# Batched cross-attention with residual, high/low split float32r matmuls

A Trainium2 kernel in raw Bass, and a series of changes to it. Each change is traced through the code, then its result is given.

For each of eight batches the kernel projects q, k and v, forms scores and a softmax over 1024 keys, transposes the probabilities and multiplies them with v, then adds the v bias and `x1`. Operands are split into a rounded float32r part and a remainder, so each product is a sum of matmuls; scalar makes the high parts, while vector and gpsimd make the low parts. Sync loads and stores, tensor runs the matmuls and transposes, and each engine runs a written-out opening and a `Fori` over seven batches, followed on all but gpsimd by a last batch. `acc_ps`, `s_ps` and `t_ps` have two slots each, and `probs` holds four of the eight 128-row score tiles at a time. Ordering between engines is by counting semaphores, whose thresholds in the batches are computed from the batch and tile index.

## The reference

~~~python
import numpy as np
import jax
import jax.numpy as jnp
def _softmax(x, axis=-1):
    return jax.nn.softmax(x, axis=axis)
def _gelu(x):
    return jax.nn.gelu(x, approximate=True)
def _silu(x):
    return jax.nn.silu(x)
def _sigmoid(x):
    return jax.nn.sigmoid(x)
def _layernorm(x, axis=-1, eps=1e-05):
    m = jnp.mean(x, axis=axis, keepdims=True)
    v = jnp.var(x, axis=axis, keepdims=True)
    return (x - m) / jnp.sqrt(v + eps)
def _scatter_add(tgt, idx, src, axis=0):
    return tgt.at[idx].add(src)
def _segment_sum(src, seg, n):
    return jax.ops.segment_sum(src, seg, n)
kernel_name = 'mk_xattn_seq_d1_seqx_r2_d3dc25'
def setup_inputs(seed: int=0):
    np.random.seed(seed)
    _w = jnp.asarray
    def _rec_inputs():
        import jax
        import jax.numpy as jnp
        _rk = jax.random.key(seed)
        x = -0.0003929 + 0.9999 * jax.random.normal(jax.random.fold_in(_rk, 1), (8, 512, 1024), jnp.float32)
        _lenS = 512 - jax.random.randint(jax.random.fold_in(_rk, 7), (8,), 0, max(1, 512 // 4) + 1, jnp.int32)
        _lenS2 = 512 - jax.random.randint(jax.random.fold_in(_rk, 8), (8,), 0, max(1, 512 // 4) + 1, jnp.int32)
        _ctx_2048P = jax.random.normal(jax.random.fold_in(_rk, 11), (8, 16, 1024), jnp.float32)
        _ctx_2048c = jax.random.dirichlet(jax.random.fold_in(_rk, 511), 0.3 * jnp.ones((16,), jnp.float32), (8, 512))
        _ctx_2048t = jnp.einsum('bsk,bkd->bsd', _ctx_2048c, _ctx_2048P)
        _ctx_2048t = _ctx_2048t * jax.lax.rsqrt(jnp.mean(jnp.square(_ctx_2048t)) + 1e-12) * 0.953939
        ctx_2048 = 2.81802e-05 + 1.00001 * (_ctx_2048t + 0.3 * jax.random.normal(jax.random.fold_in(_rk, 611), (8, 512, 1024), jnp.float32))
        return (x, ctx_2048)
    x, ctx_2048 = _rec_inputs()
    def _L0_xattn_setup():
        import jax, jax.numpy as jnp
        import numpy as np
        B, C1, C2, N = (8, 512, 512, 1024)
        D = C2 // 8
        key = jax.random.key(seed)
        ks = jax.random.split(key, 8)
        s1 = 1.0 / np.sqrt(C1)
        s2 = 1.0 / np.sqrt(C2)
        return {'x1': jax.random.normal(ks[0], (B, C1, N), jnp.float32), 'x2': jax.random.normal(ks[1], (B, C2, N), jnp.float32), 'Wq': jax.random.uniform(ks[2], (D, C1), jnp.float32, -s1, s1), 'bq': jax.random.uniform(ks[3], (D,), jnp.float32, -s1, s1), 'Wk': jax.random.uniform(ks[4], (D, C2), jnp.float32, -s2, s2), 'bk': jax.random.uniform(ks[5], (D,), jnp.float32, -s2, s2), 'Wv': jax.random.uniform(ks[6], (C1, C2), jnp.float32, -s2, s2), 'bv': jax.random.uniform(ks[7], (C1,), jnp.float32, -s2, s2)}
    _L0_xattn_all = _L0_xattn_setup()
    _L0_xattn_in = {k: v for k, v in _L0_xattn_all.items() if k in ('Wq', 'bq', 'Wk', 'bk', 'Wv', 'bv')}
    del _L0_xattn_all
    return {'x': x, 'ctx_2048': ctx_2048, 'L0_xattn_Wq': _L0_xattn_in['Wq'], 'L0_xattn_bq': _L0_xattn_in['bq'], 'L0_xattn_Wk': _L0_xattn_in['Wk'], 'L0_xattn_bk': _L0_xattn_in['bk'], 'L0_xattn_Wv': _L0_xattn_in['Wv'], 'L0_xattn_bv': _L0_xattn_in['bv']}
def reference(x, ctx_2048, L0_xattn_Wq, L0_xattn_bq, L0_xattn_Wk, L0_xattn_bk, L0_xattn_Wv, L0_xattn_bv):
    import jax
    import jax.numpy as jnp
    def _L0_xattn_ref(x1, x2, Wq, bq, Wk, bk, Wv, bv):
        import jax, jax.numpy as jnp
        import numpy as np
        B, C1, C2, N = (8, 512, 512, 1024)
        D = C2 // 8
        q = jnp.einsum('bcn,dc->bnd', x1, Wq) + bq
        k = jnp.einsum('bcn,dc->bdn', x2, Wk) + bk[:, None]
        v = jnp.einsum('bcn,dc->bdn', x2, Wv) + bv[:, None]
        attn = jax.nn.softmax(jnp.einsum('bnd,bdm->bnm', q, k), axis=2)
        attn_out = jnp.einsum('bcm,bnm->bcn', v, attn)
        return attn_out + x1
    x = _L0_xattn_ref(x, ctx_2048, L0_xattn_Wq, L0_xattn_bq, L0_xattn_Wk, L0_xattn_bk, L0_xattn_Wv, L0_xattn_bv)
    return x
_drawn_inputs = setup_inputs
def setup_inputs(seed=0):
    import zlib
    import numpy as np
    out = dict(_drawn_inputs(seed))
    spreads = {}
    factors = {'L0_xattn_bq': 2.746, 'L0_xattn_bk': 8.0}
    for name, (base, spread) in spreads.items():
        noise = np.random.default_rng([zlib.crc32(name.encode()), seed]).standard_normal(out[name].shape)
        drawn = base * np.exp(spread * noise) if base else spread * noise
        out[name] = jnp.asarray(drawn.astype(out[name].dtype))
    for name, factor in factors.items():
        out[name] = (out[name] * factor).astype(out[name].dtype)
    return out
~~~

## The kernel

This version passes the check below.

~~~python
from contextlib import ExitStack
import concourse.bass as bass
from concourse import mybir
F32 = mybir.dt.float32
F32R = mybir.dt.float32r
ACT = mybir.ActivationFunctionType
ALU = mybir.AluOpType
AX_X = mybir.AxisListType.X
B, C, N, D = 8, 512, 1024, 64
P = 128
KT = C // P
CT = C // P
MT = N // P
HALVES = 2
NH = N // HALVES
NT = NH // P
ST = HALVES * NT
OG = HALVES * CT
ACC = MT + OG
OUTS = 4
FREE = 2
def build(nc, x1_d, x2_d, wq_d, bq_d, wk_d, bk_d, wv_d, bv_d, out_d):
    with ExitStack() as ctx:
        def sb(name, shape, dt):
            return ctx.enter_context(nc.sbuf_tensor(name, shape, dt))
        def psum(name, shape):
            return ctx.enter_context(nc.psum_tensor(name, shape, F32))
        def sem(name):
            return ctx.enter_context(nc.semaphore(name))
        x1 = sb("x1", [P, 2 * KT * N], F32)
        x2 = sb("x2", [P, 2, N], F32)
        xs_hi = sb("xs_hi", [P, KT, N], F32R)
        xs_lo = sb("xs_lo", [P, KT, N], F32R)
        vt_hi = sb("vt_hi", [P, MT, C], F32R)
        vt_lo = sb("vt_lo", [P, MT, C], F32R)
        probs = sb("probs", [P, NT, N], F32)
        pt_hi = sb("pt_hi", [P, MT, NH], F32R)
        pt_lo = sb("pt_lo", [P, MT, NH], F32R)
        q_st = sb("q_st", [P, N], F32R)
        k_hh = sb("k_hh", [P, N], F32R)
        k_ll = sb("k_ll", [P, N], F32R)
        cross = sb("cross", [D, N], F32)
        full = sb("full", [D, N], F32)
        o_sb = sb("o_sb", [P, OUTS, NH], F32)
        wv_hi = sb("wv_hi", [P, KT, C], F32R)
        wv_lo = sb("wv_lo", [P, KT, C], F32R)
        wq_s = sb("wq_s", [P, KT, P], F32R)
        wk_s = sb("wk_s", [P, KT, P], F32R)
        ident = sb("ident", [P, P], F32)
        bias_q = sb("bias_q", [D, 1], F32)
        bias_k = sb("bias_k", [D, 1], F32)
        bias_v = sb("bias_v", [P, CT], F32)
        negmax = sb("negmax", [P, ST], F32)
        rowsum = sb("rowsum", [P, ST], F32)
        inv = sb("inv", [P, ST], F32)
        wv_raw = probs[:, 0:2, :].rearrange("p a (k c) -> p (a k) c", c=C)
        wq_raw = probs[:, 2, 0:KT * D].rearrange("p (k d) -> p k d", d=D)
        wk_raw = probs[:, 2, KT * D:2 * KT * D].rearrange("p (k d) -> p k d", d=D)
        x0_hi = pt_hi[:].rearrange("p (k a) n -> p k (a n)", k=KT)
        x0_lo = pt_lo[:].rearrange("p (k a) n -> p k (a n)", k=KT)
        acc_ps = psum("acc_ps", [P, 2, NH])
        s_ps = psum("s_ps", [P, 2, 2, NH])
        t_ps = psum("t_ps", [P, 2, NH])
        s_wk = sem("s_wk")
        s_wq = sem("s_wq")
        s_wv = [sem(f"s_wv_{k}") for k in range(KT)]
        s_x20 = [sem(f"s_x20_{k}") for k in range(KT)]
        s_x1 = [sem(f"s_x1_{k}") for k in range(KT)]
        s_x2 = [sem(f"s_x2_{i}") for i in range(2)]
        s_out = [sem(f"s_out_{i}") for i in range(OUTS)]
        s_id0 = sem("s_id0")
        s_id = sem("s_id")
        s_wkhi = sem("s_wkhi")
        s_wklo = sem("s_wklo")
        s_wqhi = sem("s_wqhi")
        s_wqlo = sem("s_wqlo")
        s_wvhi = sem("s_wvhi")
        s_wvlo = sem("s_wvlo")
        s_x1hi = sem("s_x1hi")
        s_x1lo_e = sem("s_x1lo_e")
        s_x1lo_o = sem("s_x1lo_o")
        s_x2hi = sem("s_x2hi")
        s_x2lo = sem("s_x2lo")
        s_q = sem("s_q")
        s_k = sem("s_k")
        s_qcross = sem("s_qcross")
        s_kcross = sem("s_kcross")
        s_qsum = sem("s_qsum")
        s_ksum = sem("s_ksum")
        s_qhi = sem("s_qhi")
        s_qlo = sem("s_qlo")
        s_khi = sem("s_khi")
        s_klo = sem("s_klo")
        s_s = sem("s_s")
        s_max = sem("s_max")
        s_exp = sem("s_exp")
        s_inv = sem("s_inv")
        s_norm = sem("s_norm")
        s_t = sem("s_t")
        s_thi = sem("s_thi")
        s_tlo = sem("s_tlo")
        s_v = sem("s_v")
        s_vhi = sem("s_vhi")
        s_o = sem("s_o")
        s_acc = sem("s_acc")
        block = ctx.enter_context(nc.Block())
        def x1_tile(b, k, lo=0, n=N):
            at = (b % 2) * (KT * N) + (k * N + lo)
            return x1[:, bass.ds(at, n)]
        def x2_raw0(k):
            return x1_tile(1, k)
        @block.sync
        def _(sp):
            def load_x2(b, k):
                sp.dma_start(x2[:, k % 2, :], x2_d[b, k * P:(k + 1) * P, :]).then_inc(s_x2[k % 2], 16)
            def store(b, h, c):
                g = h * CT + c
                sp.wait_ge(s_acc, b * ACC + FREE + MT + g + 1)
                sp.dma_start(out_d[b, c * P:(c + 1) * P, h * NH:(h + 1) * NH],
                             o_sb[:, g % OUTS, :]).then_inc(s_out[g % OUTS], 16)
            def batch(b, last):
                if not last:
                    nb = b + 1
                    sp.wait_ge(s_acc, b * ACC + FREE)
                    sp.wait_ge(s_x1hi, b * KT + KT)
                    sp.wait_ge(s_x2lo, b * KT + KT)
                    for k in range(KT):
                        sp.dma_start(x1_tile(nb, k),
                                     x1_d[nb, k * P:(k + 1) * P, :]).then_inc(s_x1[k], 16)
                    for k in range(2):
                        load_x2(nb, k)
                for h in range(HALVES):
                    for c in range(CT):
                        store(b, h, c)
                        if not last and h == 0 and c in (1, 2):
                            sp.wait_ge(s_x2lo, b * KT + KT + c)
                            load_x2(nb, 1 + c)
            sp.dma_start(wk_raw, wk_d.rearrange("(k p) d -> p k d", p=P)).then_inc(s_wk, 16)
            for k in range(KT):
                rows = slice(k * P, (k + 1) * P)
                sp.dma_start(x2_raw0(k), x2_d[0, rows, :]).then_inc(s_x20[k], 16)
                sp.dma_start(wv_raw[:, k, :], wv_d[rows, :]).then_inc(s_wv[k], 16)
                if k == 0:
                    sp.dma_start(bias_k[:], bk_d.rearrange("(d a) -> d a", a=1)).then_inc(s_wk, 16)
            for k in range(KT):
                sp.dma_start(x1_tile(0, k), x1_d[0, k * P:(k + 1) * P, :]).then_inc(s_x1[k], 16)
                if k == 0:
                    sp.dma_start(wq_raw, wq_d.rearrange("(k p) d -> p k d", p=P)).then_inc(s_wq, 16)
                    sp.dma_start(bias_q[:], bq_d.rearrange("(d a) -> d a", a=1)).then_inc(s_wq, 16)
                    sp.dma_start(bias_v[:], bv_d.rearrange("(p c) -> p c", p=P)).then_inc(s_wq, 16)
            with sp.Fori(0, B - 1) as b:
                batch(b, False)
            batch(B - 1, True)
            for i in range(OUTS):
                sp.wait_ge(s_out[i], 16 * (B * OG // OUTS + 1))
        @block.gpsimd
        def _(pool):
            def low(out, src, hi):
                return nc.gpsimd.tensor_tensor(out, src, hi.bitcast(F32), ALU.subtract)
            nc.gpsimd.memset(ident[:], 0.0).then_inc(s_id0, 1)
            pool.wait_ge(s_id0, 1)
            nc.gpsimd.affine_select(out=ident[:], in_=ident[:], compare_op=ALU.not_equal, fill=1.0, base=0,
                                    pattern=[[-1, P]], channel_multiplier=1).then_inc(s_id, 1)
            for k in (0, 2):
                pool.wait_ge(s_x1hi, k + 1)
                low(x0_lo[:, k, :], x1_tile(0, k), x0_hi[:, k, :]).then_inc(s_x1lo_e, 1)
            with pool.Fori(0, B - 1) as b:
                for k in (0, 2):
                    pool.wait_ge(s_x1hi, b * KT + KT + k + 1)
                    low(xs_lo[:, k, :], x1_tile(b + 1, k), xs_hi[:, k, :]).then_inc(s_x1lo_e, 1)
                for k in range(KT):
                    pool.wait_ge(s_x2hi, b * KT + KT + k + 1)
                    low(xs_lo[:, k, :], x2[:, k % 2, :], xs_hi[:, k, :]).then_inc(s_x2lo, 1)
        @block.scalar
        def _(act):
            def copy(out, in_):
                return nc.scalar.activation(out, in_, ACT.Copy)
            def round_x1(b, k):
                act.wait_ge(s_x1[k], (b + 1) * 16)
                copy(xs_hi[:, k, :], x1_tile(b, k)).then_inc(s_x1hi, 1)
            def round_x2(b, k):
                act.wait_ge(s_x2[k % 2], (b * 2 + k // 2 - 1) * 16)
                copy(xs_hi[:, k, :], x2[:, k % 2, :]).then_inc(s_x2hi, 1)
            def cross_rows(slot):
                return copy(cross[:], s_ps[D:2 * D, slot, :, :].rearrange("p a n -> p (a n)"))
            def q_post(b):
                act.wait_ge(s_q, b + 1)
                cross_rows(0).then_inc(s_qcross, 1)
                act.wait_ge(s_qsum, b + 1)
                copy(q_st[0:D, :], full[:]).then_inc(s_qhi, 1)
            def k_cross(b):
                act.wait_ge(s_k, b + 1)
                cross_rows(1).then_inc(s_kcross, 1)
            def k_high(b):
                act.wait_ge(s_ksum, b + 1)
                for half in range(2):
                    copy(k_hh[half * D:(half + 1) * D, :], full[:]).then_inc(s_khi, 1)
            def exp(b, t):
                act.wait_ge(s_max, b * ST + t + 1)
                nc.scalar.activation(probs[:, t % NT, :], s_ps[:, t % 2, :, :].rearrange("p a n -> p (a n)"),
                                     ACT.Exp, bias=negmax[:, t:t + 1],
                                     accum_out=rowsum[:, t:t + 1]).then_inc(s_exp, 1)
            def v_hi(b, m):
                act.wait_ge(s_v, b * MT + m + 1)
                copy(vt_hi[:, m, :], acc_ps[:, m % 2, :]).then_inc(s_vhi, 1)
            def t_hi(b, h, m):
                act.wait_ge(s_t, b * 2 * MT + h * MT + m + 1)
                copy(pt_hi[:, m, :], t_ps[:, m % 2, :]).then_inc(s_thi, 1)
            def batch(b, last):
                nb = b + 1
                if not last:
                    round_x1(nb, 0)
                    round_x1(nb, 1)
                t_hi(b, 0, MT - 2)
                t_hi(b, 0, MT - 1)
                exp(b, 4)
                if not last:
                    round_x1(nb, 2)
                exp(b, 5)
                if not last:
                    round_x1(nb, 3)
                exp(b, 6)
                exp(b, 7)
                if not last:
                    q_post(nb)
                    round_x2(nb, 0)
                    round_x2(nb, 1)
                for m in range(MT):
                    t_hi(b, 1, m)
                    if not last and m == 3:
                        round_x2(nb, 2)
                    if not last and m == 6:
                        round_x2(nb, 3)
                if last:
                    return
                k_cross(nb)
                k_high(nb)
                for t in range(NT):
                    exp(nb, t)
                for m in range(MT):
                    v_hi(nb, m)
                    if m >= 2:
                        t_hi(nb, 0, m - 2)
            act.wait_ge(s_wk, 2 * 16)
            copy(wk_s[:, :, 0:D], wk_raw).then_inc(s_wkhi, 1)
            for k in range(KT):
                act.wait_ge(s_x20[k], 16)
                copy(xs_hi[:, k, :], x2_raw0(k)).then_inc(s_x2hi, 1)
                act.wait_ge(s_wv[k], 16)
                copy(wv_hi[:, k, :], wv_raw[:, k, :]).then_inc(s_wvhi, 1)
            def round_x0(k):
                act.wait_ge(s_x1[k], 16)
                copy(x0_hi[:, k, :], x1_tile(0, k)).then_inc(s_x1hi, 1)
            act.wait_ge(s_wq, 3 * 16)
            copy(wq_s[:, :, 0:D], wq_raw).then_inc(s_wqhi, 1)
            round_x0(0)
            k_cross(0)
            v_hi(0, 0)
            round_x0(1)
            v_hi(0, 1)
            k_high(0)
            round_x0(2)
            v_hi(0, 2)
            round_x0(3)
            v_hi(0, 3)
            q_post(0)
            v_hi(0, 4)
            v_hi(0, 5)
            act.wait_ge(s_wqlo, 1)
            act.wait_ge(s_wklo, 1)
            act.wait_ge(s_wvlo, KT)
            exp(0, 0)
            exp(0, 1)
            v_hi(0, 6)
            exp(0, 2)
            v_hi(0, 7)
            exp(0, 3)
            for m in range(MT - 2):
                t_hi(0, 0, m)
            with act.Fori(0, B - 1) as b:
                batch(b, False)
            batch(B - 1, True)
        @block.vector
        def _(dve):
            def sub(out, a, hi):
                return nc.vector.tensor_tensor(out, a, hi.bitcast(F32), ALU.subtract)
            def join(bias, slot):
                return nc.vector.scalar_tensor_tensor(
                    out=full[:], in0=s_ps[0:D, slot, :, :].rearrange("p a n -> p (a n)"), scalar=bias[:, 0:1],
                    in1=cross[:], op0=ALU.add, op1=ALU.add)
            def q_sum(b):
                dve.wait_ge(s_qcross, b + 1)
                join(bias_q, 0).then_inc(s_qsum, 1)
            def q_low(b):
                dve.wait_ge(s_qhi, b + 1)
                sub(q_st[D:2 * D, :], full[:], q_st[0:D, :]).then_inc(s_qlo, 1)
            def k_sum(b):
                dve.wait_ge(s_kcross, b + 1)
                join(bias_k, 1).then_inc(s_ksum, 1)
            def k_low(b):
                for half in range(2):
                    dve.wait_ge(s_khi, b * 2 + half + 1)
                    sub(k_ll[half * D:(half + 1) * D, :], full[:], k_hh[0:D, :]).then_inc(s_klo, 1)
            def low_x1(b, k):
                dve.wait_ge(s_x1hi, b * KT + k + 1)
                sub(xs_lo[:, k, :], x1_tile(b, k), xs_hi[:, k, :]).then_inc(s_x1lo_o, 1)
            def neg_max(b, t):
                dve.wait_ge(s_s, b * ST + t + 1)
                nc.vector.tensor_reduce(negmax[:, t:t + 1], s_ps[:, t % 2, :, :].rearrange("p a n -> p (a n)"),
                                        AX_X, ALU.max, negate=True).then_inc(s_max, 1)
            def normalise(b, t):
                dve.wait_ge(s_exp, b * ST + t + 1)
                nc.vector.reciprocal(inv[:, t:t + 1], rowsum[:, t:t + 1]).then_inc(s_inv, 1)
                dve.wait_ge(s_inv, b * ST + t + 1)
                nc.vector.tensor_scalar(probs[:, t % NT, :], probs[:, t % NT, :], inv[:, t:t + 1], None,
                                        ALU.mult).then_inc(s_norm, 1)
            def v_lo(b, m):
                dve.wait_ge(s_vhi, b * MT + m + 1)
                sub(vt_lo[:, m, :], acc_ps[:, m % 2, :], vt_hi[:, m, :]).then_inc(s_acc, 1)
            def t_lo(b, h, m):
                dve.wait_ge(s_thi, b * 2 * MT + h * MT + m + 1)
                sub(pt_lo[:, m, :], t_ps[:, m % 2, :], pt_hi[:, m, :]).then_inc(s_tlo, 1)
            def out(b, h, c):
                g = h * CT + c
                dve.wait_ge(s_o, b * OG + g + 1)
                dve.wait_ge(s_out[g % OUTS], (b * HALVES + h + 1) * 16)
                nc.vector.scalar_tensor_tensor(
                    out=o_sb[:, g % OUTS, :], in0=acc_ps[:, g % 2, :], scalar=bias_v[:, c:c + 1],
                    in1=x1_tile(b, c, h * NH, NH), op0=ALU.add, op1=ALU.add).then_inc(s_acc, 1)
            def batch(b, last):
                nb = b + 1
                neg_max(b, 4)
                t_lo(b, 0, MT - 2)
                t_lo(b, 0, MT - 1)
                if not last:
                    low_x1(nb, 1)
                neg_max(b, 5)
                normalise(b, 4)
                out(b, 0, 0)
                neg_max(b, 6)
                normalise(b, 5)
                if not last:
                    low_x1(nb, 3)
                neg_max(b, 7)
                normalise(b, 6)
                out(b, 0, 1)
                normalise(b, 7)
                if not last:
                    q_sum(nb)
                    q_low(nb)
                out(b, 0, 2)
                for m in range(MT - 1):
                    t_lo(b, 1, m)
                out(b, 0, 3)
                t_lo(b, 1, MT - 1)
                out(b, 1, 0)
                if not last:
                    k_sum(nb)
                    k_low(nb)
                out(b, 1, 1)
                if last:
                    out(b, 1, 2)
                    out(b, 1, 3)
                    return
                neg_max(nb, 0)
                out(b, 1, 2)
                neg_max(nb, 1)
                normalise(nb, 0)
                neg_max(nb, 2)
                normalise(nb, 1)
                out(b, 1, 3)
                neg_max(nb, 3)
                normalise(nb, 2)
                normalise(nb, 3)
                for m in range(MT):
                    v_lo(nb, m)
                    if m >= 2:
                        t_lo(nb, 0, m - 2)
            for i in range(OUTS):
                nc.vector.memset(o_sb[:, i, 0:1], 0.0).then_inc(s_out[i], 16)
            nc.vector.memset(negmax[:], 0.0).then_inc(s_acc, FREE)
            nc.vector.memset(rowsum[:], 0.0).then_inc(s_tlo, FREE)
            dve.wait_ge(s_wkhi, 1)
            sub(wk_s[:, :, D:2 * D], wk_raw, wk_s[:, :, 0:D]).then_inc(s_wklo, 1)
            for k in range(KT):
                dve.wait_ge(s_x2hi, k + 1)
                sub(xs_lo[:, k, :], x2_raw0(k), xs_hi[:, k, :]).then_inc(s_x2lo, 1)
                dve.wait_ge(s_wvhi, k + 1)
                sub(wv_lo[:, k, :], wv_raw[:, k, :], wv_hi[:, k, :]).then_inc(s_wvlo, 1)
            def low_x0(k):
                dve.wait_ge(s_x1hi, k + 1)
                sub(x0_lo[:, k, :], x1_tile(0, k), x0_hi[:, k, :]).then_inc(s_x1lo_o, 1)
            dve.wait_ge(s_wqhi, 1)
            sub(wq_s[:, :, D:2 * D], wq_raw, wq_s[:, :, 0:D]).then_inc(s_wqlo, 1)
            k_sum(0)
            v_lo(0, 0)
            low_x0(1)
            v_lo(0, 1)
            k_low(0)
            v_lo(0, 2)
            low_x0(3)
            v_lo(0, 3)
            q_sum(0)
            q_low(0)
            v_lo(0, 4)
            v_lo(0, 5)
            neg_max(0, 0)
            neg_max(0, 1)
            normalise(0, 0)
            v_lo(0, 6)
            neg_max(0, 2)
            normalise(0, 1)
            v_lo(0, 7)
            neg_max(0, 3)
            normalise(0, 2)
            normalise(0, 3)
            for m in range(MT - 2):
                t_lo(0, 0, m)
            with dve.Fori(0, B - 1) as b:
                batch(b, False)
            batch(B - 1, True)
        @block.tensor
        def _(pe):
            def project_tile(weights, hi, lo, slot, k):
                for part, x in enumerate((hi, lo)):
                    for h in range(HALVES):
                        mm = nc.tensor.matmul(s_ps[:, slot, h, :], weights[:, k, :],
                                              x[:, k, h * NH:(h + 1) * NH],
                                              start=(k == 0 and part == 0), stop=(k == KT - 1 and part == 1))
                return mm
            def scores(t):
                for h in range(HALVES):
                    cols = slice(h * NH, (h + 1) * NH)
                    nc.tensor.matmul(s_ps[:, t % 2, h, :], q_st[:, t * P:(t + 1) * P], k_hh[:, cols],
                                     start=True, stop=False)
                    mm = nc.tensor.matmul(s_ps[:, t % 2, h, :], q_st[:, t * P:(t + 1) * P], k_ll[:, cols],
                                          start=False, stop=True)
                mm.then_inc(s_s, 1)
            def scores_next(b, t):
                if t == 0:
                    pe.wait_ge(s_qsum, b + 1)
                    pe.wait_ge(s_qlo, b + 1)
                    pe.wait_ge(s_klo, b * 2 + 2)
                elif t == 1:
                    pe.wait_ge(s_ksum, b + 1)
                else:
                    pe.wait_ge(s_exp, b * ST + t - 1)
                scores(t)
            def scores_here(b, t):
                pe.wait_ge(s_exp, b * ST + t - 1)
                scores(t)
            def turn(b, h, m):
                if m == 0:
                    pe.wait_ge(s_norm, b * ST + (h + 1) * NT)
                pe.wait_ge(s_tlo, b * 2 * MT + h * MT + m + 1)
                for i in range(NT):
                    mm = nc.tensor.transpose(t_ps[:, m % 2, i * P:(i + 1) * P],
                                             probs[:, i, m * P:(m + 1) * P], ident[:])
                mm.then_inc(s_t, 1)
            def v_tile(m, k):
                cols = slice(m * P, (m + 1) * P)
                for x, w in ((xs_hi, wv_hi), (xs_hi, wv_lo), (xs_lo, wv_hi)):
                    mm = nc.tensor.matmul(acc_ps[:, m % 2, :], x[:, k, cols], w[:, k, :],
                                          start=(k == 0 and w is wv_hi and x is xs_hi),
                                          stop=(k == KT - 1 and x is xs_lo))
                return mm
            def v_group(b, m):
                pe.wait_ge(s_acc, b * ACC + m + 1)
                for k in range(KT):
                    mm = v_tile(m, k)
                mm.then_inc(s_v, 1)
            def out_part(b, h, c, m):
                g = h * CT + c
                if m == 0:
                    pe.wait_ge(s_acc, b * ACC + MT + g + 1)
                if c == 0:
                    if h == 0 and m == MT - 1:
                        pe.wait_ge(s_acc, b * ACC + FREE + MT)
                    pe.wait_ge(s_tlo, b * 2 * MT + FREE + h * MT + m + 1)
                cols = slice(c * P, (c + 1) * P)
                for v, p in ((vt_hi, pt_hi), (vt_hi, pt_lo), (vt_lo, pt_hi)):
                    mm = nc.tensor.matmul(acc_ps[:, g % 2, :], v[:, m, cols], p[:, m, :],
                                          start=(m == 0 and v is vt_hi and p is pt_hi),
                                          stop=(m == MT - 1 and v is vt_lo))
                if m == MT - 1:
                    mm.then_inc(s_o, 1)
            def q_next(b):
                pe.wait_ge(s_exp, b * ST - 1)
                pe.wait_ge(s_x1lo_e, b * 2 + 2)
                pe.wait_ge(s_x1lo_o, b * 2 + 2)
                for k in range(KT):
                    mm = project_tile(wq_s, xs_hi, xs_lo, 0, k)
                mm.then_inc(s_q, 1)
            def k_next(b):
                pe.wait_ge(s_exp, b * ST)
                pe.wait_ge(s_x2lo, b * KT + KT)
                for k in range(KT):
                    mm = project_tile(wk_s, xs_hi, xs_lo, 1, k)
                mm.then_inc(s_k, 1)
            def batch(b, last):
                nb = b + 1
                for c in range(CT):
                    for m in range(MT):
                        if c < 2 and m % 4 == 0:
                            scores_here(b, NT + 2 * c + m // 4)
                        if c == 2 and m == 0 and not last:
                            q_next(nb)
                        out_part(b, 0, c, m)
                        if c == 0 and m in (1, 3):
                            turn(b, 0, MT - 2 + m // 2)
                        if c == CT - 1:
                            turn(b, 1, m)
                for c in range(CT):
                    for m in range(MT):
                        if not last:
                            if c == 1 and m == 0:
                                k_next(nb)
                            if (c, m) in ((2, 4), (3, 0), (3, 4)):
                                scores_next(nb, 2 * c + m // 4 - 5)
                        out_part(b, 1, c, m)
                if last:
                    return
                scores_next(nb, 3)
                for m in range(MT):
                    v_group(nb, m)
                    if m >= 2:
                        turn(nb, 0, m - 2)
            pe.wait_ge(s_id, 1)
            pe.wait_ge(s_wklo, 1)
            pe.wait_ge(s_acc, FREE)
            for k in range(KT):
                pe.wait_ge(s_x2lo, k + 1)
                mk = project_tile(wk_s, xs_hi, xs_lo, 1, k)
                if k == KT - 1:
                    mk.then_inc(s_k, 1)
                pe.wait_ge(s_wvlo, k + 1)
                for m in range(2):
                    mv = v_tile(m, k)
                    if k == KT - 1:
                        mv.then_inc(s_v, 1)
            v_group(0, 2)
            v_group(0, 3)
            pe.wait_ge(s_wqlo, 1)
            for k in range(KT):
                pe.wait_ge((s_x1lo_e, s_x1lo_o)[k % 2], k // 2 + 1)
                mq = project_tile(wq_s, x0_hi, x0_lo, 0, k)
            mq.then_inc(s_q, 1)
            v_group(0, 4)
            v_group(0, 5)
            scores_next(0, 0)
            scores_next(0, 1)
            v_group(0, 6)
            scores_next(0, 2)
            v_group(0, 7)
            scores_next(0, 3)
            for m in range(MT - 2):
                turn(0, 0, m)
            with pe.Fori(0, B - 1) as b:
                batch(b, False)
            batch(B - 1, True)
_INS = ["x", "ctx_2048", "L0_xattn_Wq", "L0_xattn_bq", "L0_xattn_Wk", "L0_xattn_bk", "L0_xattn_Wv", "L0_xattn_bv"]
def kernel(**inputs):
    import numpy as _np
    import concourse.bacc as _bacc
    from concourse import mybir as _mybir
    from concourse.bass_utils import run_bass_kernel_spmd as _run
    nc = _bacc.Bacc("TRN2", target_bir_lowering=False, num_devices=1)
    arrays, args = {}, []
    for name in _INS:
        a = _np.asarray(inputs[name])
        if a.ndim == 2:
            a = a.T
        if name == "L0_xattn_bv":
            a = a.reshape(CT, P).T.reshape(C)
        a = _np.ascontiguousarray(a)
        arrays[f"in_{name}_dram"] = a
        args.append(nc.dram_tensor(f"in_{name}_dram", a.shape, _mybir.dt.from_np(a.dtype), kind="ExternalInput").ap())
    out = nc.dram_tensor("out_dram", (B, C, N), F32, kind="ExternalOutput").ap()
    build(nc, *args, out)
    r = _run(nc, [arrays], core_ids=[0])
    return r.results[0]["out_dram"]
~~~

## The check

Each version is built for the chip and then run in the instruction-level simulator with its race detector on. The run must end, and the outputs must be finite and agree with the reference within bounds. A version can fail by a data race (a PSUM bank conflict among them), a semaphore race, a deadlock, NaN or inf, wrong values, a read of memory that it has not written, or a refusal by the build. The simulator fills memory that was never written with NaN and refuses most reads of bytes that still belong to an earlier tile.

## Change 1, to the kernel above

~~~diff
--- before.py
+++ after.py
@@ -17,6 +17,7 @@
 ST = HALVES * NT
 OG = HALVES * CT
 ACC = MT + OG
+VT = MT // 2
 OUTS = 4
 FREE = 2
 def build(nc, x1_d, x2_d, wq_d, bq_d, wk_d, bk_d, wv_d, bv_d, out_d):
@@ -210,14 +211,14 @@
                 nb = b + 1
                 if not last:
                     round_x1(nb, 0)
+                for m in range(VT, MT):
+                    t_hi(b, 0, m)
+                exp(b, 4)
+                if not last:
                     round_x1(nb, 1)
-                t_hi(b, 0, MT - 2)
-                t_hi(b, 0, MT - 1)
-                exp(b, 4)
+                exp(b, 5)
                 if not last:
                     round_x1(nb, 2)
-                exp(b, 5)
-                if not last:
                     round_x1(nb, 3)
                 exp(b, 6)
                 exp(b, 7)
@@ -239,8 +240,13 @@
                     exp(nb, t)
                 for m in range(MT):
                     v_hi(nb, m)
-                    if m >= 2:
-                        t_hi(nb, 0, m - 2)
+                    if m >= MT - VT:
+                        t_hi(nb, 0, m - (MT - VT))
+            act.dma_start(wk_raw, wk_d.rearrange("(k p) d -> p k d", p=P)).then_inc(s_wk, 16)
+            act.dma_start(bias_k[:], bk_d.rearrange("(d a) -> d a", a=1)).then_inc(s_wk, 16)
+            act.dma_start(wq_raw, wq_d.rearrange("(k p) d -> p k d", p=P)).then_inc(s_wq, 16)
+            act.dma_start(bias_q[:], bq_d.rearrange("(d a) -> d a", a=1)).then_inc(s_wq, 16)
+            act.dma_start(bias_v[:], bv_d.rearrange("(p c) -> p c", p=P)).then_inc(s_wq, 16)
             act.wait_ge(s_wk, 2 * 16)
             copy(wk_s[:, :, 0:D], wk_raw).then_inc(s_wkhi, 1)
             for k in range(KT):
@@ -258,24 +264,24 @@
             v_hi(0, 0)
             round_x0(1)
             v_hi(0, 1)
+            round_x0(2)
             k_high(0)
-            round_x0(2)
+            round_x0(3)
             v_hi(0, 2)
-            round_x0(3)
+            q_post(0)
             v_hi(0, 3)
-            q_post(0)
             v_hi(0, 4)
-            v_hi(0, 5)
             act.wait_ge(s_wqlo, 1)
             act.wait_ge(s_wklo, 1)
             act.wait_ge(s_wvlo, KT)
             exp(0, 0)
             exp(0, 1)
+            v_hi(0, 5)
+            exp(0, 2)
+            exp(0, 3)
             v_hi(0, 6)
-            exp(0, 2)
             v_hi(0, 7)
-            exp(0, 3)
-            for m in range(MT - 2):
+            for m in range(VT):
                 t_hi(0, 0, m)
             with act.Fori(0, B - 1) as b:
                 batch(b, False)
@@ -330,13 +336,13 @@
             def batch(b, last):
                 nb = b + 1
                 neg_max(b, 4)
-                t_lo(b, 0, MT - 2)
-                t_lo(b, 0, MT - 1)
-                if not last:
-                    low_x1(nb, 1)
+                for m in range(VT, MT):
+                    t_lo(b, 0, m)
                 neg_max(b, 5)
                 normalise(b, 4)
                 out(b, 0, 0)
+                if not last:
+                    low_x1(nb, 1)
                 neg_max(b, 6)
                 normalise(b, 5)
                 if not last:
@@ -374,8 +380,8 @@
                 normalise(nb, 3)
                 for m in range(MT):
                     v_lo(nb, m)
-                    if m >= 2:
-                        t_lo(nb, 0, m - 2)
+                    if m >= MT - VT:
+                        t_lo(nb, 0, m - (MT - VT))
             for i in range(OUTS):
                 nc.vector.memset(o_sb[:, i, 0:1], 0.0).then_inc(s_out[i], 16)
             nc.vector.memset(negmax[:], 0.0).then_inc(s_acc, FREE)
@@ -397,24 +403,24 @@
             low_x0(1)
             v_lo(0, 1)
             k_low(0)
+            low_x0(3)
             v_lo(0, 2)
-            low_x0(3)
-            v_lo(0, 3)
             q_sum(0)
             q_low(0)
+            v_lo(0, 3)
             v_lo(0, 4)
-            v_lo(0, 5)
             neg_max(0, 0)
             neg_max(0, 1)
             normalise(0, 0)
-            v_lo(0, 6)
+            v_lo(0, 5)
+            normalise(0, 1)
             neg_max(0, 2)
-            normalise(0, 1)
-            v_lo(0, 7)
             neg_max(0, 3)
             normalise(0, 2)
+            v_lo(0, 6)
             normalise(0, 3)
-            for m in range(MT - 2):
+            v_lo(0, 7)
+            for m in range(VT):
                 t_lo(0, 0, m)
             with dve.Fori(0, B - 1) as b:
                 batch(b, False)
@@ -506,8 +512,8 @@
                         if c == 2 and m == 0 and not last:
                             q_next(nb)
                         out_part(b, 0, c, m)
-                        if c == 0 and m in (1, 3):
-                            turn(b, 0, MT - 2 + m // 2)
+                        if c == 0 and m < MT - VT:
+                            turn(b, 0, VT + m)
                         if c == CT - 1:
                             turn(b, 1, m)
                 for c in range(CT):
@@ -523,8 +529,8 @@
                 scores_next(nb, 3)
                 for m in range(MT):
                     v_group(nb, m)
-                    if m >= 2:
-                        turn(nb, 0, m - 2)
+                    if m >= MT - VT:
+                        turn(nb, 0, m - (MT - VT))
             pe.wait_ge(s_id, 1)
             pe.wait_ge(s_wklo, 1)
             pe.wait_ge(s_acc, FREE)
@@ -539,21 +545,21 @@
                     if k == KT - 1:
                         mv.then_inc(s_v, 1)
             v_group(0, 2)
-            v_group(0, 3)
             pe.wait_ge(s_wqlo, 1)
             for k in range(KT):
                 pe.wait_ge((s_x1lo_e, s_x1lo_o)[k % 2], k // 2 + 1)
                 mq = project_tile(wq_s, x0_hi, x0_lo, 0, k)
             mq.then_inc(s_q, 1)
+            v_group(0, 3)
             v_group(0, 4)
-            v_group(0, 5)
             scores_next(0, 0)
             scores_next(0, 1)
+            v_group(0, 5)
+            scores_next(0, 2)
+            scores_next(0, 3)
             v_group(0, 6)
-            scores_next(0, 2)
             v_group(0, 7)
-            scores_next(0, 3)
-            for m in range(MT - 2):
+            for m in range(VT):
                 turn(0, 0, m)
             with pe.Fori(0, B - 1) as b:
                 batch(b, False)
~~~

The change issues the `wk_raw`, `wq_raw` and bias loads from the scalar queue and moves two of the eight first-half transposes from the value phase into the next batch's output loop. Two things are to be checked: whether `s_wk` at 32 and `s_wq` at 48 mean that no load into those buffers is still outstanding, and whether `turn`, `t_hi` and `t_lo` take the tiles in one common order.

On the sync queue the loads of `wk_raw` and `bias_k` each raise `s_wk` by 16, and three more loads each raise `s_wq` by 16. The diff deletes none of them. The scalar queue now issues the same five loads, the first into `wk_raw` with no wait before it. `s_wk` ends at 64 against `act.wait_ge(s_wk, 2 * 16)`, and `s_wq` at 96 against `3 * 16`.

`wk_raw` is `probs[:, 2, 256:512]`. Two queues write it and no semaphore wait stands between them. The Trainium skill's "DMA: Bandwidth & Descriptors" states that only a full completion count orders transfers, and that each engine posts its own +1. Eight engines that finish all four loads post 8 × 4 = 32 while the other eight have landed nothing.

The transposes agree: `turn`, `t_hi` and `t_lo` each take 0–3 in the opening or value phase and 4–7 in the output loop. The doubled loads remain, and with them unordered writes into `probs`.

Verdict: it fails with a data race.

Result: the version failed with a data race.

~~~text
RaceCondition: Single-core race (core 0)
WRITE(probs) without proper synchronization with prior op WRITE(probs) that updates s_wk to 16, but this WRITE only waited on s_wk >= 0. Both are SDMA packets (numbered per (queue, engine) ring, over the whole run, in the order their producers registered them): prior is packets on HWDGE queue of SP (qSPDynamicHW) engines 0,1,2,3,4,5,6,7,8,9,10,11,12,13,14,15 (#0 on engine 0); current is packets on HWDGE queue of Activation (qActDynamicHW) engines 0,1,2,3,4,5,6,7,8,9,10,11,12,13,14,15 (#0 on engine 0): different DMA queues, and nothing but a waited semaphore orders packets across queues. Remedy [cut]
[cut]
~~~

## Change 2, to the kernel above

~~~diff
--- before.py
+++ after.py
@@ -122,7 +122,6 @@
                 if not last:
                     nb = b + 1
                     sp.wait_ge(s_acc, b * ACC + FREE)
-                    sp.wait_ge(s_x1hi, b * KT + KT)
                     sp.wait_ge(s_x2lo, b * KT + KT)
                     for k in range(KT):
                         sp.dma_start(x1_tile(nb, k),
~~~

The change removes the sync engine's wait on `s_x1hi` before it loads the next batch's `x1` and `x2` tiles. Two things are to be checked: whether the `s_acc` and `s_x2lo` waits alone cover every reader of the `x1` slot being overwritten, including `x2_raw0`, and whether each `s_x1[k]` threshold still means that the awaited batch's tile has fully landed.

For b = 0 the `x1` loads go to slot 1, where `x2_raw0` lies. Its readers are scalar's four copies and vector's four `sub` calls, and `sub` k first waits for `s_x2hi` at k + 1, so `s_x2lo` at 4 covers all eight. For b ≥ 1 the slot held batch b − 1, whose last reader is `out(b - 1, 1, 3)`. `s_acc` at `b * ACC + FREE` counts 2 plus 16 for each finished batch, so that reader is covered too.

The thresholds are another matter. `s_x1[1]` gets 16 from batch 0's load and 16 more from batch 1's. `round_x0(1)` waits for 16, behind `k_cross(0)` and `v_hi(0, 0)`. At b = 0 sync now needs only `s_acc` at 2, given by a memset, and `s_x2lo` at 4; neither follows that wait.

Both loads can then be in flight on one semaphore. The Trainium skill's "DMA: Bandwidth & Descriptors" has 16 engines each post +1, so eight engines done with both loads give 16 while the other eight still owe batch 0's rows.

Verdict: it fails with a semaphore race.

Result: the version failed with a semaphore race.

~~~text
SemaphoreRace: Activation (I-313) waits for semaphore $111 s_x1_1 >= 16, which can be met by SP (I-66) (incremented it to 16) and also by SP (I-109) (incremented it to 32): on hardware the wait may pass after either.
~~~

## Change 3, to the kernel above

This one passes the check and is taken as given; later changes start from it.

~~~diff
--- before.py
+++ after.py
@@ -17,6 +17,7 @@
 ST = HALVES * NT
 OG = HALVES * CT
 ACC = MT + OG
+VT = MT // 2
 OUTS = 4
 FREE = 2
 def build(nc, x1_d, x2_d, wq_d, bq_d, wk_d, bk_d, wv_d, bv_d, out_d):
~~~

## Change 4, on top of change 3

~~~diff
--- before.py
+++ after.py
@@ -136,19 +136,12 @@
                         if not last and h == 0 and c in (1, 2):
                             sp.wait_ge(s_x2lo, b * KT + KT + c)
                             load_x2(nb, 1 + c)
-            sp.dma_start(wk_raw, wk_d.rearrange("(k p) d -> p k d", p=P)).then_inc(s_wk, 16)
             for k in range(KT):
                 rows = slice(k * P, (k + 1) * P)
                 sp.dma_start(x2_raw0(k), x2_d[0, rows, :]).then_inc(s_x20[k], 16)
                 sp.dma_start(wv_raw[:, k, :], wv_d[rows, :]).then_inc(s_wv[k], 16)
-                if k == 0:
-                    sp.dma_start(bias_k[:], bk_d.rearrange("(d a) -> d a", a=1)).then_inc(s_wk, 16)
             for k in range(KT):
                 sp.dma_start(x1_tile(0, k), x1_d[0, k * P:(k + 1) * P, :]).then_inc(s_x1[k], 16)
-                if k == 0:
-                    sp.dma_start(wq_raw, wq_d.rearrange("(k p) d -> p k d", p=P)).then_inc(s_wq, 16)
-                    sp.dma_start(bias_q[:], bq_d.rearrange("(d a) -> d a", a=1)).then_inc(s_wq, 16)
-                    sp.dma_start(bias_v[:], bv_d.rearrange("(p c) -> p c", p=P)).then_inc(s_wq, 16)
             with sp.Fori(0, B - 1) as b:
                 batch(b, False)
             batch(B - 1, True)
@@ -211,14 +204,14 @@
                 nb = b + 1
                 if not last:
                     round_x1(nb, 0)
+                for m in range(VT, MT):
+                    t_hi(b, 0, m)
+                exp(b, 4)
+                if not last:
                     round_x1(nb, 1)
-                t_hi(b, 0, MT - 2)
-                t_hi(b, 0, MT - 1)
-                exp(b, 4)
+                exp(b, 5)
                 if not last:
                     round_x1(nb, 2)
-                exp(b, 5)
-                if not last:
                     round_x1(nb, 3)
                 exp(b, 6)
                 exp(b, 7)
@@ -240,8 +233,13 @@
                     exp(nb, t)
                 for m in range(MT):
                     v_hi(nb, m)
-                    if m >= 2:
-                        t_hi(nb, 0, m - 2)
+                    if m >= MT - VT:
+                        t_hi(nb, 0, m - (MT - VT))
+            act.dma_start(wk_raw, wk_d.rearrange("(k p) d -> p k d", p=P)).then_inc(s_wk, 16)
+            act.dma_start(bias_k[:], bk_d.rearrange("(d a) -> d a", a=1)).then_inc(s_wk, 16)
+            act.dma_start(wq_raw, wq_d.rearrange("(k p) d -> p k d", p=P)).then_inc(s_wq, 16)
+            act.dma_start(bias_q[:], bq_d.rearrange("(d a) -> d a", a=1)).then_inc(s_wq, 16)
+            act.dma_start(bias_v[:], bv_d.rearrange("(p c) -> p c", p=P)).then_inc(s_wq, 16)
             act.wait_ge(s_wk, 2 * 16)
             copy(wk_s[:, :, 0:D], wk_raw).then_inc(s_wkhi, 1)
             for k in range(KT):
@@ -259,24 +257,24 @@
             v_hi(0, 0)
             round_x0(1)
             v_hi(0, 1)
+            round_x0(2)
             k_high(0)
-            round_x0(2)
+            round_x0(3)
             v_hi(0, 2)
-            round_x0(3)
+            q_post(0)
             v_hi(0, 3)
-            q_post(0)
             v_hi(0, 4)
-            v_hi(0, 5)
             act.wait_ge(s_wqlo, 1)
             act.wait_ge(s_wklo, 1)
             act.wait_ge(s_wvlo, KT)
             exp(0, 0)
             exp(0, 1)
+            v_hi(0, 5)
+            exp(0, 2)
+            exp(0, 3)
             v_hi(0, 6)
-            exp(0, 2)
             v_hi(0, 7)
-            exp(0, 3)
-            for m in range(MT - 2):
+            for m in range(VT):
                 t_hi(0, 0, m)
             with act.Fori(0, B - 1) as b:
                 batch(b, False)
@@ -331,10 +329,8 @@
             def batch(b, last):
                 nb = b + 1
                 neg_max(b, 4)
-                t_lo(b, 0, MT - 2)
-                t_lo(b, 0, MT - 1)
-                if not last:
-                    low_x1(nb, 1)
+                for m in range(VT, MT):
+                    t_lo(b, 0, m)
                 neg_max(b, 5)
                 normalise(b, 4)
                 out(b, 0, 0)
@@ -398,24 +394,24 @@
             low_x0(1)
             v_lo(0, 1)
             k_low(0)
+            low_x0(3)
             v_lo(0, 2)
-            low_x0(3)
-            v_lo(0, 3)
             q_sum(0)
             q_low(0)
+            v_lo(0, 3)
             v_lo(0, 4)
-            v_lo(0, 5)
             neg_max(0, 0)
             neg_max(0, 1)
             normalise(0, 0)
-            v_lo(0, 6)
+            v_lo(0, 5)
+            normalise(0, 1)
             neg_max(0, 2)
-            normalise(0, 1)
-            v_lo(0, 7)
             neg_max(0, 3)
             normalise(0, 2)
+            v_lo(0, 6)
             normalise(0, 3)
-            for m in range(MT - 2):
+            v_lo(0, 7)
+            for m in range(VT):
                 t_lo(0, 0, m)
             with dve.Fori(0, B - 1) as b:
                 batch(b, False)
@@ -507,8 +503,8 @@
                         if c == 2 and m == 0 and not last:
                             q_next(nb)
                         out_part(b, 0, c, m)
-                        if c == 0 and m in (1, 3):
-                            turn(b, 0, MT - 2 + m // 2)
+                        if c == 0 and m < MT - VT:
+                            turn(b, 0, VT + m)
                         if c == CT - 1:
                             turn(b, 1, m)
                 for c in range(CT):
@@ -524,8 +520,8 @@
                 scores_next(nb, 3)
                 for m in range(MT):
                     v_group(nb, m)
-                    if m >= 2:
-                        turn(nb, 0, m - 2)
+                    if m >= MT - VT:
+                        turn(nb, 0, m - (MT - VT))
             pe.wait_ge(s_id, 1)
             pe.wait_ge(s_wklo, 1)
             pe.wait_ge(s_acc, FREE)
@@ -540,21 +536,21 @@
                     if k == KT - 1:
                         mv.then_inc(s_v, 1)
             v_group(0, 2)
-            v_group(0, 3)
             pe.wait_ge(s_wqlo, 1)
             for k in range(KT):
                 pe.wait_ge((s_x1lo_e, s_x1lo_o)[k % 2], k // 2 + 1)
                 mq = project_tile(wq_s, x0_hi, x0_lo, 0, k)
             mq.then_inc(s_q, 1)
+            v_group(0, 3)
             v_group(0, 4)
-            v_group(0, 5)
             scores_next(0, 0)
             scores_next(0, 1)
+            v_group(0, 5)
+            scores_next(0, 2)
+            scores_next(0, 3)
             v_group(0, 6)
-            scores_next(0, 2)
             v_group(0, 7)
-            scores_next(0, 3)
-            for m in range(MT - 2):
+            for m in range(VT):
                 turn(0, 0, m)
             with pe.Fori(0, B - 1) as b:
                 batch(b, False)
~~~

The change moves the `wk_raw`, `wq_raw` and bias loads to the scalar queue, reorders the opening, and edits the loops to split the first-half transposes at `VT`. Two things are to be checked: whether vector's `batch` still produces `xs_lo[:, 1, :]` and the `s_x1lo_o` count `q_next` awaits, and whether its `t_lo` calls visit each tile once, in the order of `turn` and `t_hi`.

Gpsimd writes `xs_lo` of the next `x1` for k = 0 and 2 only; the odd tiles belong to vector's `low_x1`. The diff deletes `low_x1(nb, 1)` along with the two old `t_lo` lines and puts only the `range(VT, MT)` loop in their place. `low_x0(1)` and `low_x0(3)` bring `s_x1lo_o` to 2, and batch 0's `low_x1(nb, 3)` makes 3. `q_next(1)` waits for `b * 2 + 2` = 4.

Vector's next increment lies in batch 1. In batch 0 it goes on to `q_sum(1)` and stops on `s_qcross` at 2. Scalar raises that in `q_post(1)`, which first waits for `s_q` at 2, and only the end of `q_next(1)` raises `s_q` to 2. Tensor waits on vector, vector on scalar, scalar on tensor.

The `t_lo` order is faulty as well. The value phase keeps `t_lo(nb, 0, m - 2)`, tiles 0–5, before 4–7, so 4 and 5 come twice. That loop ends vector's batch 0, behind `q_sum(nb)`, so the missing low part stops everything first.

Verdict: it deadlocks.

Result: the version deadlocked.

~~~text
DeadlockException: Deadlock detected!
simulate(): machine quiescent with 42 timeline(s) still parked — deadlock:
  core 0 I-1406: parked on DeviceAcquire { device: Engine { engine: PE, component: WAIT_STAGE }, role: OTHER, parts: DeviceParts { mask: 65535, mode: 0 } }
  core 0 I-1406: parked on SemWait { wait: SyncWait { sync_type: semaphore, id: 130, ant_name: Some("s_x1lo_o"), wait_mode: sem_ge_reg, wait_value: None, wait_reg: Some("PE_tmp_1402") }, receive_overhead_ns: 29 }
  core 0 I-1407: parked on DeviceAcquire { device: Engine { engine: PE, component: WAIT_STAGE }, role: OTHER, parts: DeviceParts { mask: 65535, mode: 0 } }
  core 0 I-1408: parked on DeviceAcquire { device: Engine { engine: PE, component: WAIT_STAGE }, role: OTHER, parts: DeviceParts { mask: 65535, mode: 0 } }
[cut]
~~~

## Change 5, on top of change 3

~~~diff
--- before.py
+++ after.py
@@ -136,19 +136,12 @@
                         if not last and h == 0 and c in (1, 2):
                             sp.wait_ge(s_x2lo, b * KT + KT + c)
                             load_x2(nb, 1 + c)
-            sp.dma_start(wk_raw, wk_d.rearrange("(k p) d -> p k d", p=P)).then_inc(s_wk, 16)
             for k in range(KT):
                 rows = slice(k * P, (k + 1) * P)
                 sp.dma_start(x2_raw0(k), x2_d[0, rows, :]).then_inc(s_x20[k], 16)
                 sp.dma_start(wv_raw[:, k, :], wv_d[rows, :]).then_inc(s_wv[k], 16)
-                if k == 0:
-                    sp.dma_start(bias_k[:], bk_d.rearrange("(d a) -> d a", a=1)).then_inc(s_wk, 16)
             for k in range(KT):
                 sp.dma_start(x1_tile(0, k), x1_d[0, k * P:(k + 1) * P, :]).then_inc(s_x1[k], 16)
-                if k == 0:
-                    sp.dma_start(wq_raw, wq_d.rearrange("(k p) d -> p k d", p=P)).then_inc(s_wq, 16)
-                    sp.dma_start(bias_q[:], bq_d.rearrange("(d a) -> d a", a=1)).then_inc(s_wq, 16)
-                    sp.dma_start(bias_v[:], bv_d.rearrange("(p c) -> p c", p=P)).then_inc(s_wq, 16)
             with sp.Fori(0, B - 1) as b:
                 batch(b, False)
             batch(B - 1, True)
@@ -211,14 +204,14 @@
                 nb = b + 1
                 if not last:
                     round_x1(nb, 0)
+                for m in range(VT, MT):
+                    t_hi(b, 0, m)
+                exp(b, 4)
+                if not last:
                     round_x1(nb, 1)
-                t_hi(b, 0, MT - 2)
-                t_hi(b, 0, MT - 1)
-                exp(b, 4)
+                exp(b, 5)
                 if not last:
                     round_x1(nb, 2)
-                exp(b, 5)
-                if not last:
                     round_x1(nb, 3)
                 exp(b, 6)
                 exp(b, 7)
@@ -240,8 +233,13 @@
                     exp(nb, t)
                 for m in range(MT):
                     v_hi(nb, m)
-                    if m >= 2:
-                        t_hi(nb, 0, m - 2)
+                    if m >= MT - VT:
+                        t_hi(nb, 0, m - (MT - VT))
+            act.dma_start(wk_raw, wk_d.rearrange("(k p) d -> p k d", p=P)).then_inc(s_wk, 16)
+            act.dma_start(bias_k[:], bk_d.rearrange("(d a) -> d a", a=1)).then_inc(s_wk, 16)
+            act.dma_start(wq_raw, wq_d.rearrange("(k p) d -> p k d", p=P)).then_inc(s_wq, 16)
+            act.dma_start(bias_q[:], bq_d.rearrange("(d a) -> d a", a=1)).then_inc(s_wq, 16)
+            act.dma_start(bias_v[:], bv_d.rearrange("(p c) -> p c", p=P)).then_inc(s_wq, 16)
             act.wait_ge(s_wk, 2 * 16)
             copy(wk_s[:, :, 0:D], wk_raw).then_inc(s_wkhi, 1)
             for k in range(KT):
@@ -259,24 +257,24 @@
             v_hi(0, 0)
             round_x0(1)
             v_hi(0, 1)
+            round_x0(2)
             k_high(0)
-            round_x0(2)
+            round_x0(3)
             v_hi(0, 2)
-            round_x0(3)
+            q_post(0)
             v_hi(0, 3)
-            q_post(0)
             v_hi(0, 4)
-            v_hi(0, 5)
             act.wait_ge(s_wqlo, 1)
             act.wait_ge(s_wklo, 1)
             act.wait_ge(s_wvlo, KT)
             exp(0, 0)
             exp(0, 1)
+            v_hi(0, 5)
+            exp(0, 2)
+            exp(0, 3)
             v_hi(0, 6)
-            exp(0, 2)
             v_hi(0, 7)
-            exp(0, 3)
-            for m in range(MT - 2):
+            for m in range(VT):
                 t_hi(0, 0, m)
             with act.Fori(0, B - 1) as b:
                 batch(b, False)
@@ -331,13 +329,13 @@
             def batch(b, last):
                 nb = b + 1
                 neg_max(b, 4)
-                t_lo(b, 0, MT - 2)
-                t_lo(b, 0, MT - 1)
-                if not last:
-                    low_x1(nb, 1)
+                for m in range(VT, MT):
+                    t_lo(b, 0, m)
                 neg_max(b, 5)
                 normalise(b, 4)
                 out(b, 0, 0)
+                if not last:
+                    low_x1(nb, 1)
                 neg_max(b, 6)
                 normalise(b, 5)
                 if not last:
@@ -375,8 +373,8 @@
                 normalise(nb, 3)
                 for m in range(MT):
                     v_lo(nb, m)
-                    if m >= 2:
-                        t_lo(nb, 0, m - 2)
+                    if m >= MT - VT:
+                        t_lo(nb, 0, m - (MT - VT))
             for i in range(OUTS):
                 nc.vector.memset(o_sb[:, i, 0:1], 0.0).then_inc(s_out[i], 16)
             nc.vector.memset(negmax[:], 0.0).then_inc(s_acc, FREE)
@@ -398,24 +396,24 @@
             low_x0(1)
             v_lo(0, 1)
             k_low(0)
+            low_x0(3)
             v_lo(0, 2)
-            low_x0(3)
-            v_lo(0, 3)
             q_sum(0)
             q_low(0)
+            v_lo(0, 3)
             v_lo(0, 4)
-            v_lo(0, 5)
             neg_max(0, 0)
             neg_max(0, 1)
             normalise(0, 0)
-            v_lo(0, 6)
+            v_lo(0, 5)
+            normalise(0, 1)
             neg_max(0, 2)
-            normalise(0, 1)
-            v_lo(0, 7)
             neg_max(0, 3)
             normalise(0, 2)
+            v_lo(0, 6)
             normalise(0, 3)
-            for m in range(MT - 2):
+            v_lo(0, 7)
+            for m in range(VT):
                 t_lo(0, 0, m)
             with dve.Fori(0, B - 1) as b:
                 batch(b, False)
@@ -507,8 +505,8 @@
                         if c == 2 and m == 0 and not last:
                             q_next(nb)
                         out_part(b, 0, c, m)
-                        if c == 0 and m in (1, 3):
-                            turn(b, 0, MT - 2 + m // 2)
+                        if c == 0 and m < MT - VT:
+                            turn(b, 0, VT + m)
                         if c == CT - 1:
                             turn(b, 1, m)
                 for c in range(CT):
@@ -524,8 +522,8 @@
                 scores_next(nb, 3)
                 for m in range(MT):
                     v_group(nb, m)
-                    if m >= 2:
-                        turn(nb, 0, m - 2)
+                    if m >= MT - VT:
+                        turn(nb, 0, m - (MT - VT))
             pe.wait_ge(s_id, 1)
             pe.wait_ge(s_wklo, 1)
             pe.wait_ge(s_acc, FREE)
~~~

The change moves the `wk_raw`, `wq_raw` and bias loads to the scalar queue, splits the first-half transposes at `VT` in the batch loops, and reorders the scalar and vector openings. Two things are to be checked: whether exactly one `turn` feeds each `t_hi` and `t_lo` across the opening and batch 0, and whether `wk_raw` and `wq_raw` are fully read before `exp` overwrites `probs`.

Tensor's opening keeps `for m in range(MT - 2):` around `turn(0, 0, m)`, which turns tiles 0–5. Batch 0's new `turn(b, 0, VT + m)` then turns 4–7, so there are ten turns, with 4 and 5 done twice. `t_hi` and `t_lo` run eight times each: `range(VT)` in the openings, `range(VT, MT)` in `batch`.

Tile 4 uses `t_ps[:, 0, :]`. The opening's `turn(0, 0, 4)` raises `s_t` to 5, which releases `t_hi(0, 0, 4)` in scalar's batch 0. The second `turn(0, 0, 4)` waits only for `s_tlo` at 5, which is `FREE` = 2 plus `t_lo` of tiles 0–2. Nothing in that count, nor in the 6 that `turn(0, 0, 5)` awaited before it, follows `t_hi(0, 0, 4)`, so tensor can write the bank while scalar reads it. The Trainium skill's "PSUM — Partial Sum Buffer" makes a TensorE write and a ScalarE read of one bank and quadrant at once a collision.

`wk_raw` and `wq_raw` are safe: `act.wait_ge(s_wqlo, 1)` and `act.wait_ge(s_wklo, 1)` precede `exp(0, 0)`, and each `sub` behind them waited for scalar's copy.

Verdict: it fails with a data race.

Result: the version failed with a data race.

~~~text
PsumBankConflict: PSUM bank conflict (core 0): PE WRITE(t_ps) and the earlier Activation READ(t_ps) both use PSUM bank 6, partitions 0-31, and nothing orders them: the earlier instruction is Activation instruction #42 and engine PE is only synchronized with Activation instructions through #40. Two engines may not access one 2048-byte PSUM bank within the same 32-partition quadrant at the same time, reads included and whether or not their bytes overlap (here partitions 0-127 on Activation and 0-127 on PE): the bank is one single-ported RAM per partition and the hardware does not arbitrate. On trn2 the NEFF runs to completion and NRT reports TRAINIUM_NC_ERROR_TYPE_PSUM_COLLISION (NRT_EXEC_COMPLETED_WITH_ERR, code 1004), a colliding read can return corrupted data and a colliding Activation or DVE write is mostly dropped; measured for every pairing of a PE write, an Activation read or write and a DVE read or write in one block, clean across quadrants and across banks. Order the two with a semaphore wait, or put them on different banks. (neuron-cc's scheduler fences such pairs, in a pass concourse does not run; Tile serializes the accesses to each PSUM bank.)
[cut]
~~~

## Change 6, on top of change 3

~~~diff
--- before.py
+++ after.py
@@ -136,19 +136,12 @@
                         if not last and h == 0 and c in (1, 2):
                             sp.wait_ge(s_x2lo, b * KT + KT + c)
                             load_x2(nb, 1 + c)
-            sp.dma_start(wk_raw, wk_d.rearrange("(k p) d -> p k d", p=P)).then_inc(s_wk, 16)
             for k in range(KT):
                 rows = slice(k * P, (k + 1) * P)
                 sp.dma_start(x2_raw0(k), x2_d[0, rows, :]).then_inc(s_x20[k], 16)
                 sp.dma_start(wv_raw[:, k, :], wv_d[rows, :]).then_inc(s_wv[k], 16)
-                if k == 0:
-                    sp.dma_start(bias_k[:], bk_d.rearrange("(d a) -> d a", a=1)).then_inc(s_wk, 16)
             for k in range(KT):
                 sp.dma_start(x1_tile(0, k), x1_d[0, k * P:(k + 1) * P, :]).then_inc(s_x1[k], 16)
-                if k == 0:
-                    sp.dma_start(wq_raw, wq_d.rearrange("(k p) d -> p k d", p=P)).then_inc(s_wq, 16)
-                    sp.dma_start(bias_q[:], bq_d.rearrange("(d a) -> d a", a=1)).then_inc(s_wq, 16)
-                    sp.dma_start(bias_v[:], bv_d.rearrange("(p c) -> p c", p=P)).then_inc(s_wq, 16)
             with sp.Fori(0, B - 1) as b:
                 batch(b, False)
             batch(B - 1, True)
@@ -211,14 +204,14 @@
                 nb = b + 1
                 if not last:
                     round_x1(nb, 0)
+                for m in range(VT, MT):
+                    t_hi(b, 0, m)
+                exp(b, 4)
+                if not last:
                     round_x1(nb, 1)
-                t_hi(b, 0, MT - 2)
-                t_hi(b, 0, MT - 1)
-                exp(b, 4)
+                exp(b, 5)
                 if not last:
                     round_x1(nb, 2)
-                exp(b, 5)
-                if not last:
                     round_x1(nb, 3)
                 exp(b, 6)
                 exp(b, 7)
@@ -240,8 +233,13 @@
                     exp(nb, t)
                 for m in range(MT):
                     v_hi(nb, m)
-                    if m >= 2:
-                        t_hi(nb, 0, m - 2)
+                    if m >= MT - VT:
+                        t_hi(nb, 0, m - (MT - VT))
+            act.dma_start(wk_raw, wk_d.rearrange("(k p) d -> p k d", p=P)).then_inc(s_wk, 16)
+            act.dma_start(bias_k[:], bk_d.rearrange("(d a) -> d a", a=1)).then_inc(s_wk, 16)
+            act.dma_start(wq_raw, wq_d.rearrange("(k p) d -> p k d", p=P)).then_inc(s_wq, 16)
+            act.dma_start(bias_q[:], bq_d.rearrange("(d a) -> d a", a=1)).then_inc(s_wq, 16)
+            act.dma_start(bias_v[:], bv_d.rearrange("(p c) -> p c", p=P)).then_inc(s_wq, 16)
             act.wait_ge(s_wk, 2 * 16)
             copy(wk_s[:, :, 0:D], wk_raw).then_inc(s_wkhi, 1)
             for k in range(KT):
@@ -331,13 +329,13 @@
             def batch(b, last):
                 nb = b + 1
                 neg_max(b, 4)
-                t_lo(b, 0, MT - 2)
-                t_lo(b, 0, MT - 1)
-                if not last:
-                    low_x1(nb, 1)
+                for m in range(VT, MT):
+                    t_lo(b, 0, m)
                 neg_max(b, 5)
                 normalise(b, 4)
                 out(b, 0, 0)
+                if not last:
+                    low_x1(nb, 1)
                 neg_max(b, 6)
                 normalise(b, 5)
                 if not last:
@@ -375,8 +373,8 @@
                 normalise(nb, 3)
                 for m in range(MT):
                     v_lo(nb, m)
-                    if m >= 2:
-                        t_lo(nb, 0, m - 2)
+                    if m >= MT - VT:
+                        t_lo(nb, 0, m - (MT - VT))
             for i in range(OUTS):
                 nc.vector.memset(o_sb[:, i, 0:1], 0.0).then_inc(s_out[i], 16)
             nc.vector.memset(negmax[:], 0.0).then_inc(s_acc, FREE)
@@ -398,24 +396,24 @@
             low_x0(1)
             v_lo(0, 1)
             k_low(0)
+            low_x0(3)
             v_lo(0, 2)
-            low_x0(3)
-            v_lo(0, 3)
             q_sum(0)
             q_low(0)
+            v_lo(0, 3)
             v_lo(0, 4)
-            v_lo(0, 5)
             neg_max(0, 0)
             neg_max(0, 1)
             normalise(0, 0)
-            v_lo(0, 6)
+            v_lo(0, 5)
+            normalise(0, 1)
             neg_max(0, 2)
-            normalise(0, 1)
-            v_lo(0, 7)
             neg_max(0, 3)
             normalise(0, 2)
+            v_lo(0, 6)
             normalise(0, 3)
-            for m in range(MT - 2):
+            v_lo(0, 7)
+            for m in range(VT):
                 t_lo(0, 0, m)
             with dve.Fori(0, B - 1) as b:
                 batch(b, False)
@@ -507,8 +505,8 @@
                         if c == 2 and m == 0 and not last:
                             q_next(nb)
                         out_part(b, 0, c, m)
-                        if c == 0 and m in (1, 3):
-                            turn(b, 0, MT - 2 + m // 2)
+                        if c == 0 and m < MT - VT:
+                            turn(b, 0, VT + m)
                         if c == CT - 1:
                             turn(b, 1, m)
                 for c in range(CT):
@@ -524,8 +522,8 @@
                 scores_next(nb, 3)
                 for m in range(MT):
                     v_group(nb, m)
-                    if m >= 2:
-                        turn(nb, 0, m - 2)
+                    if m >= MT - VT:
+                        turn(nb, 0, m - (MT - VT))
             pe.wait_ge(s_id, 1)
             pe.wait_ge(s_wklo, 1)
             pe.wait_ge(s_acc, FREE)
@@ -540,21 +538,21 @@
                     if k == KT - 1:
                         mv.then_inc(s_v, 1)
             v_group(0, 2)
-            v_group(0, 3)
             pe.wait_ge(s_wqlo, 1)
             for k in range(KT):
                 pe.wait_ge((s_x1lo_e, s_x1lo_o)[k % 2], k // 2 + 1)
                 mq = project_tile(wq_s, x0_hi, x0_lo, 0, k)
             mq.then_inc(s_q, 1)
+            v_group(0, 3)
             v_group(0, 4)
-            v_group(0, 5)
             scores_next(0, 0)
             scores_next(0, 1)
+            v_group(0, 5)
+            scores_next(0, 2)
+            scores_next(0, 3)
             v_group(0, 6)
-            scores_next(0, 2)
             v_group(0, 7)
-            scores_next(0, 3)
-            for m in range(MT - 2):
+            for m in range(VT):
                 turn(0, 0, m)
             with pe.Fori(0, B - 1) as b:
                 batch(b, False)
~~~

The change moves the `wk_raw`, `wq_raw` and bias loads to the scalar queue, splits the first-half transposes at `VT`, and reorders the opening on the vector and tensor engines. Two things are to be checked: whether the opening's `v_group`, `scores_next`, `exp` and `normalise` waits can all be met without a cycle, and whether every `turn(b, 0, m)` is done reading `probs` before `exp(b, 4)` overwrites it.

Scalar's `v_hi(0, 6)` stands before `exp(0, 2)` and needs `v_group(0, 6)`. That group stands behind `scores_next(0, 2)` and `scores_next(0, 3)`, which need `s_exp` at 1 and 2, from `exp(0, 0)` and `exp(0, 1)`. It also needs `s_acc` at 7, reached by `v_lo(0, 4)`, which precedes `neg_max(0, 0)`. There is no cycle.

`exp(b, 4)` follows `t_hi(b, 0, 7)`, which waits for `s_t` at `b * 16 + 8`. Eight turns make that count, so every read of `probs` by them is over.

Apart from the loads, scalar's opening is untouched and still runs `t_hi(0, 0, m)` for `range(MT - 2)`, tiles 0–5. Its batch 0 then runs 4–7, giving ten calls for eight turns. The first `t_hi(0, 0, 4)` lets `t_lo(0, 0, 4)` raise `s_tlo` to 7, which releases `turn(0, 0, 6)` into `t_ps[:, 0, :]`. The second `t_hi(0, 0, 4)` reads that same bank, yet waits only for `s_t` at 5. Nothing orders it against the write of tile 6.

Verdict: it fails with a data race.

Result: the version failed with a data race.

~~~text
PsumBankConflict: PSUM bank conflict (core 0): Activation READ(t_ps) and the earlier PE WRITE(t_ps) both use PSUM bank 6, partitions 0-31, and nothing orders them: the earlier instruction is PE instruction #185 and engine Activation is only synchronized with PE instructions through #178. Two engines may not access one 2048-byte PSUM bank within the same 32-partition quadrant at the same time, reads included and whether or not their bytes overlap (here partitions 0-127 on PE and 0-127 on Activation): the bank is one single-ported RAM per partition and the hardware does not arbitrate. On trn2 the NEFF runs to completion and NRT reports TRAINIUM_NC_ERROR_TYPE_PSUM_COLLISION (NRT_EXEC_COMPLETED_WITH_ERR, code 1004), a colliding read can return corrupted data and a colliding Activation or DVE write is mostly dropped; measured for every pairing of a PE write, an Activation read or write and a DVE read or write in one block, clean across quadrants and across banks. Order the two with a semaphore wait, or put them on different banks. (neuron-cc's scheduler fences such pairs, in a pass concourse does not run; Tile serializes the accesses to each PSUM bank.)
[cut]
~~~
